# A change to a kernel

A Trainium2 kernel in raw Bass. Each change is traced through the code before it is run; then its result is given, and at the end why.

## The inputs

From the reference program:

~~~python
kernel_name = 'mk_conv_preact_d1_conv_nchw512_r4_39bca0'
_drawn_inputs = setup_inputs
def setup_inputs(seed: int=0):
    np.random.seed(seed)
    _w = jnp.asarray
    def _rec_inputs():
        import jax
        import jax.numpy as jnp
        _gk = jax.random.key(seed)
        x = -0.000125 + 0.9999 * jax.random.normal(jax.random.fold_in(_gk, 1), (4, 128, 32, 32), jnp.float32)
        return x
    x = _rec_inputs()
    def _L0_conv_setup():
        import jax, jax.numpy as jnp
        import numpy as np
        WS = 2
        NH = 8
        def window_attn(x, Wqkv, bqkv, scale, ws=WS, nh=NH):
            B, H, W, C = x.shape
            hg, wg = (H // ws, W // ws)
            hd = C // nh
            xw = x.reshape(B, hg, ws, wg, ws, C).transpose(0, 1, 3, 2, 4, 5)
            qkv = (xw @ Wqkv + bqkv).reshape(B, hg * wg, ws * ws, 3, nh, hd)
            q, k, v = jnp.transpose(qkv, (3, 0, 1, 4, 2, 5))
            attn = jax.nn.softmax(jnp.einsum('bgnqd,bgnkd->bgnqk', q, k) * scale, axis=-1)
            o = jnp.einsum('bgnqk,bgnkd->bgnqd', attn, v)
            o = o.transpose(0, 1, 3, 2, 4).reshape(B, hg, wg, ws, ws, C)
            return o.transpose(0, 1, 3, 2, 4, 5).reshape(B, H, W, C)
        key = jax.random.key(seed)
        k1, k2, k3, k4, k5 = jax.random.split(key, 5)
        B, C, H, W = (4, 128, 32, 32)
        x = jax.random.normal(k1, (B, C, H, W), dtype=jnp.float32)
        Wqkv = jax.random.normal(k2, (C, 3 * C), dtype=jnp.float32) * 0.02
        bqkv = jax.random.normal(k3, (3 * C,), dtype=jnp.float32) * 0.02
        Wproj = jax.random.normal(k4, (C, C), dtype=jnp.float32) * 0.02
        bproj = jax.random.normal(k5, (C,), dtype=jnp.float32) * 0.02
        return {'x': x, 'Wqkv': Wqkv, 'bqkv': bqkv, 'Wproj': Wproj, 'bproj': bproj}
    _L0_conv_all = _L0_conv_setup()
    _L0_conv_in = {k: v for k, v in _L0_conv_all.items() if k in ('Wqkv', 'bqkv', 'Wproj', 'bproj')}
    del _L0_conv_all
    return {'x': x, 'L0_conv_Wqkv': _L0_conv_in['Wqkv'], 'L0_conv_bqkv': _L0_conv_in['bqkv'], 'L0_conv_Wproj': _L0_conv_in['Wproj'], 'L0_conv_bproj': _L0_conv_in['bproj']}
def setup_inputs(seed=0):
    import zlib
    import numpy as np
    out = dict(_drawn_inputs(seed))
    spreads = {}
    factors = {'L0_conv_bproj': 2.777}
    for name, (base, spread) in spreads.items():
        noise = np.random.default_rng([zlib.crc32(name.encode()), seed]).standard_normal(out[name].shape)
        drawn = base * np.exp(spread * noise) if base else spread * noise
        out[name] = jnp.asarray(drawn.astype(out[name].dtype))
    for name, factor in factors.items():
        out[name] = (out[name] * factor).astype(out[name].dtype)
    return out
~~~

## The kernel

This version passes the check below. Parts that the changes do not touch are left out, as marked.

~~~python
from contextlib import ExitStack
import numpy as np
import concourse.bass as bass
from concourse import mybir
ALU = mybir.AluOpType
ACT = mybir.ActivationFunctionType
AX = mybir.AxisListType
F32 = mybir.dt.float32
BF16 = mybir.dt.bfloat16
B, C, H, W = 4, 128, 32, 32
PIX = H * W
P = 128
K = PIX // P
HEADS = 8
HD = C // HEADS
GROUP = 4
EPS = 1e-5
WIN = 4
TILE_W = 128
PAIRS = WIN * WIN
NS = PAIRS * HEADS
SCALE = HD ** -0.5
DVE_QUERIES = 3
POOL_QUERIES = WIN - DVE_QUERIES
VBUF = 3
HALVES = 2
CH = C // HALVES
TOK = CH * K
PH, PW = H // 2, W // 2
KL = PH * PW // P
TILES = [(0, 0), (0, 1), (None, 0), (1, 0), (1, 1), (2, 0), (None, 1), (2, 1), (3, 0), (3, 1)]
N = len(TILES)
POOLED = [n for n, t in enumerate(TILES) if t[0] is None]
FULL = [n for n, t in enumerate(TILES) if t[0] is not None]
STATS = [(0, 1), (1, 1), (2, 2)]
LAST = B - 1
STEPS = range(-1, N + 1)
EARLY = {2: [("xt", 2, 0)], 3: [("lt", 1)], 5: [("xt", 3, 0)]}
MID = {0: [("xt", 1, 0)], 2: [("xt", 2, 1)], 5: [("xt", 3, 1)]}
LATE = {-1: [("lt", 0)], 0: [("mean", 2), ("xt", 1, 1), ("var", 2)],
        3: [("out", 0, 0)], 4: [("out", 0, 1)], 5: [("out", 1, 0)], 6: [("out", 1, 1)],
        8: [("out", 2, 0), ("out", 2, 1)], 9: [("begin", LAST, 0), ("begin", LAST, 1)],
        10: [("end", LAST, 0), ("end", LAST, 1)]}
WARM = (12, 2, 8, 0, 4)
PROLOGUE = [("mean", 0), ("var", 0), ("xt", 0, 0), ("xt", 0, 1), ("mean", 1), ("var", 1)]
JOBS = PROLOGUE + [j for s in STEPS for part in (EARLY, MID, LATE) for j in part.get(s, [])]
NORMAL_STEP = {2: [2], 3: [3]}
def jobs_of(kinds):
    return [j for j in JOBS if j[0] in kinds]
def resize_blocks():
    def blur(n, front):
        m = np.zeros((n, n))
        for i in range(n):
            other = (i - 1 if i else 1) if front else (i + 1 if i < n - 1 else n - 2)
            m[i, i] += 0.5
            m[i, other] += 0.5
        return m
    def double(n):
        m = np.zeros((2 * n, n))
        for i in range(n):
            m[2 * i, i] += 0.75
            m[2 * i, max(i - 1, 0)] += 0.25
            m[2 * i + 1, i] += 0.75
            m[2 * i + 1, min(i + 1, n - 1)] += 0.25
        return m
    up_y, up_x = double(PH), double(PW)
    r = np.kron(up_y @ blur(PH, True), up_x) + np.kron(up_y, up_x @ blur(PW, False))
    r = r.T.reshape(KL, P, K, P)
    used = [(k, l) for k in range(K) for l in range(KL) if r[l, :, k].any()]
    return used, np.stack([r[l, :, k] for k, l in used], 1).astype(np.float32)
def halved_scores(n):
    return n > 0
def halved_values(n):
    return n < N - 1
BLOCKS, RESIZE = resize_blocks()
def conv_attention_kernel(nc, x, w_qkv, b_qkv, w_proj, b_proj, resize, out):
    x_dram = x.rearrange("b c h w -> b c (h w)")
    out_dram = out.rearrange("b f h w -> b f (h w)")
    with ExitStack() as ctx:
        def sb(name, shape, dt=F32):
            return ctx.enter_context(nc.sbuf_tensor(name, shape, dt))
        def psum(name):
            return ctx.enter_context(nc.psum_tensor(name, [P, 512], F32))
        def sem(name):
            return ctx.enter_context(nc.semaphore(name))
        ident = sb("ident", [P, P])
# ... lines 87 to 92 left out
        mixer = sb("mixer", [P, P])
        wqk_mix = sb("wqk_mix", [P, 2, C])
        wp_sb = sb("wp_sb", [P, C])
        resize_sb = sb("resize_sb", [P, len(BLOCKS), P])
        bias3 = sb("bias3", [3, 2 * C])
        minus = sb("minus", [3, 2])
        part = sb("part", [3, 2, 2 * C], BF16)
        rest = sb("rest", [3, 2 * C])
        bias_qk = sb("bias_qk", [3, 2 * C], BF16)
        bias_v = sb("bias_v", [P, 1])
        bias_p = sb("bias_p", [P, 1])
# ... lines 104 to 114 left out
        xt = sb("xt", [P, B, K * C])
        lt = sb("lt", [P, 2, 2 * KL * C])
# ... lines 117 to 129 left out
        q_ps = [psum("q_ps0"), psum("q_ps1")]
        k_ps = psum("k_ps")
        v_ps = psum("v_ps")
        sm_ps = [psum("sm_ps0"), psum("sm_ps1")]
        ot_ps = psum("ot_ps")
        job_ps = psum("job_ps")
        ST, SC, PR = slice(0, TILE_W), slice(TILE_W, TILE_W + NS), slice(2 * NS, 3 * NS)
        x0_rest = sem("x0_rest")
        x_loaded = [sem(f"x_loaded{b}") for b in range(B)]
        w_loaded, bias_loaded, bv_loaded, bp_loaded, wp_loaded, resize_loaded, mix_made = (
            sem("w_loaded"), sem("bias_loaded"), sem("bv_loaded"), sem("bp_loaded"), sem("wp_loaded"),
            sem("resize_loaded"), sem("mix_made"))
        out_stored = sem("out_stored")
        consts_set, consts_made = sem("consts_set"), sem("consts_made")
        minus_made, bias_step, bias_made = sem("minus_made"), sem("bias_step"), sem("bias_made")
        wqk_made = sem("wqk_made")
        mixer_made = sem("mixer_made")
# ... lines 147 to 150 left out
        k_made, q_made, kq_out, v_made, v_out = sem("k_made"), sem("q_made"), sem("kq_out"), sem("v_made"), sem("v_out")
# ... lines 152 to 157 left out
        job_made, job_act, job_dve = sem("job_made"), sem("job_act"), sem("job_dve")
        OUT_FIRST = jobs_of(("out",))[0]
        ACT_JOBS = jobs_of(("xt", "lt"))
        DVE_JOBS = jobs_of(("mean", "var", "out", "begin", "end"))
        def bank(job):
            if job in ACT_JOBS:
                return ot_ps if job == ("xt", 0, 1) else v_ps
            if job == ("out", LAST - 1, 1):
                return k_ps
            return {("begin", 0): v_ps, ("begin", 1): q_ps[0], ("end", 0): v_ps, ("end", 1): q_ps[0]}.get(
                (job[0], job[-1]), job_ps)
        def job_read(eng, job):
            if job in ACT_JOBS:
                eng.wait_ge(job_act, ACT_JOBS.index(job) + 1)
            else:
                eng.wait_ge(job_dve, DVE_JOBS.index(job) + 1)
        xt_view = xt[:, :, :].rearrange("f b (r s T w) -> f b r s T w", r=2, s=2, T=2)
        xt_side = xt[:, :, :].rearrange("f b (r s m) -> f b s r m", r=2, s=2)
        ot_full = ot_ps[:, :].rearrange("f (k2 s i r c4) -> f s r i k2 c4", k2=4, s=2, i=8, r=2)
        ident_full = ident[:, :].rearrange("p (a b c) -> p a b c", a=8, b=4)
        ident_chan = ident[:, :].rearrange("p (a b c) -> p a b c", a=16, b=2)
        lt_view = lt[:, :, :].rearrange("f g (r s w) -> f g r s w", r=2, s=2)
        job_pool = v_ps[:, :].rearrange("f (r s b i j) -> f b s i r j", r=2, s=2, b=2, i=8)
        ot_pool = ot_ps[:, :].rearrange("f (b s i r j) -> f s r b i j", b=2, s=2, i=8, r=2)
        ident_pool = ident[:, :].rearrange("p (a b c) -> p a b c", a=2, b=8)
        ident_pchan = ident[:, :].rearrange("p (a b c) -> p a b c", a=8, b=2)
        def plain(t, b, y):
            return t[:, b, :].rearrange("c (r y x z) -> c y r x z", y=2, x=PW, z=2)[:, y]
        def mixed(t, b, y):
            return t[:, b, :].rearrange("c (r x y z) -> c y r x z", x=PW, y=2, z=2)[:, y]
        def tokens(n, r, s):
            b, half = TILES[n]
            return lt_view[:, half, r, s] if b is None else xt_view[:, b, r, s, half]
        def query_key_operands(n, query, queries, i):
            to = qk[:, n % 2, :].rearrange("w (d q k h) -> w q k d h", d=HD, q=WIN, k=WIN)[:, query]
            q = queries[:, i * C:(i + 1) * C].rearrange("w (d h) -> w d h", d=HD).unsqueeze(1)
            keys = k_sb[:, n % 2, :].rearrange("w (k d h) -> w k d h", k=WIN, d=HD)
            return to, q.broadcast_to([P, WIN, HD, HEADS]), keys
        block = ctx.enter_context(nc.Block())
        @block.sync
        def _(sp):
            for i in range(2):
                sp.dma_start(x_sb[:, 0, i * 512:(i + 1) * 512], x_dram[0, :, i * 512:(i + 1) * 512]).then_inc(
                    x_loaded[0] if i == 0 else x0_rest, 16)
            for b in range(1, B):
                sp.dma_start(x_sb[:, b, :], x_dram[b]).then_inc(x_loaded[b], 16)
            for b in range(B - 1):
                sp.wait_ge(job_dve, DVE_JOBS.index(("out", b, 1)) + 1)
                sp.dma_start(out_dram[b], out_sb[:, b, :]).then_inc(out_stored, 16)
            for t, job in enumerate((("begin", LAST, 1), ("end", LAST, 1))):
                sp.wait_ge(job_dve, DVE_JOBS.index(job) + 1)
                sp.dma_start(out_dram[LAST, :, t * TOK:(t + 1) * TOK],
                             out_sb[:, LAST, t * TOK:(t + 1) * TOK]).then_inc(out_stored, 16)
            sp.wait_ge(out_stored, 16 * (B + 1))
        @block.gpsimd
        def _(pool):
            nc.gpsimd.memset(ident[:, :], 0.0).then_inc(consts_set, 1)
            nc.gpsimd.memset(group_mean[:, :], 1.0 / GROUP).then_inc(consts_set, 1)
            nc.gpsimd.memset(half_pow[:, :], -0.5).then_inc(consts_set, 1)
            nc.gpsimd.memset(ones3[:, :], 1.0).then_inc(consts_set, 1)
            nc.gpsimd.memset(minus[:, :], -1.0).then_inc(consts_set, 1)
            pool.wait_ge(consts_set, 5)
            nc.gpsimd.affine_select(out=minus[:, :], in_=minus[:, :], compare_op=ALU.is_gt, fill=0.0, base=0,
                                    pattern=[[-1, 2]], channel_multiplier=1).then_inc(minus_made, 1)
            nc.gpsimd.affine_select(out=ident[:, :], in_=ident[:, :], compare_op=ALU.not_equal, fill=1.0, base=0,
                                    pattern=[[-1, P]], channel_multiplier=1).then_inc(consts_made, 1)
            pool.wait_ge(consts_made, 1)
            for a in range(2):
                at = slice(a * P // 2, (a + 1) * P // 2)
                nc.gpsimd.tensor_copy(mixer[:, at].rearrange("p (x y z) -> p x y z", x=PW, y=2),
                                      ident[:, at].rearrange("p (y x z) -> p x y z", y=2, x=PW)).then_inc(mixer_made, 1)
            gm = group_mean[:, :].rearrange("p (g c) -> p g c", c=GROUP)
            nc.gpsimd.affine_select(out=gm, in_=gm, compare_op=ALU.is_ge, fill=0.0, base=0,
                                    pattern=[[-GROUP, P // GROUP], [0, GROUP]],
                                    channel_multiplier=1).then_inc(consts_set, 1)
            pool.wait_ge(consts_set, 6)
            nc.gpsimd.affine_select(out=gm, in_=gm, compare_op=ALU.is_ge, fill=0.0, base=GROUP - 1,
                                    pattern=[[GROUP, P // GROUP], [0, GROUP]],
                                    channel_multiplier=-1).then_inc(consts_made, 1)
            def inverse_std(g):
                b0, nb = STATS[g]
                pool.wait_ge(job_dve, DVE_JOBS.index(("var", g)) + 1)
                if g == 2:
                    pool.wait_ge(neg_done, 1)
                nc.gpsimd.tensor_tensor(rstd[:, b0:b0 + nb], gvar[:, b0:b0 + nb], half_pow[:, b0:b0 + nb],
                                        ALU.pow).then_inc(rstd_done, 1)
                if g == 2:
                    pool.wait_ge(rstd_done, g + 1)
                    nc.gpsimd.tensor_tensor(offset[:, b0:b0 + nb], neg_mean[:, b0:b0 + nb], rstd[:, b0:b0 + nb],
                                            ALU.mult).then_inc(offset_done, 1)
            def query_key(n):
                pool.wait_ge(kq_out, 2 * (n + 1))
                if n >= 2:
                    pool.wait_ge(st_made, n - 1)
                for i in range(POOL_QUERIES):
                    ins = nc.gpsimd.tensor_tensor(*query_key_operands(n, DVE_QUERIES + i, q_sb[:, n % 2, :], i),
                                                  ALU.mult)
                ins.then_inc(qk_pool, 1)
            def halve_scores(n):
                if not halved_scores(n):
                    return
                pool.wait_ge(qk_dve, n + 1)
                pool.wait_ge(qk_pool, n + 1)
                low, high = qk[:, n % 2, 0:HD // 2 * NS], qk[:, n % 2, HD // 2 * NS:]
                nc.gpsimd.tensor_tensor(low, low, high, ALU.add).then_inc(qk_halved, 1)
            def halve_values(n):
                if not halved_values(n):
                    return
                pool.wait_ge(pv_dve, n + 1)
                v = pv[:, n % 2, :].rearrange("w (q two kf) -> w q two kf", q=WIN, two=2)
                nc.gpsimd.tensor_tensor(v[:, :, 0], v[:, :, 0], v[:, :, 1], ALU.add).then_inc(pv_halved, 1)
            inverse_std(0)
            inverse_std(1)
# ... lines 271 to 278 left out
                if s >= 0:
                    halve_values(s)
        @block.scalar
        def _(act):
            act.dma_start(bias3[:, :], b_qkv[0:2 * C].unsqueeze(0).broadcast_to([3, 2 * C])).then_inc(bias_loaded, 16)
            act.dma_start(w_sb[:, :], w_qkv).then_inc(w_loaded, 16)
            act.dma_start(bias_v[:, :], b_qkv[2 * C:3 * C].rearrange("(p a) -> p a", a=1)).then_inc(bv_loaded, 16)
            act.dma_start(bias_p[:, :], b_proj.rearrange("(p a) -> p a", a=1)).then_inc(bp_loaded, 16)
            act.dma_start(wp_sb[:, :], w_proj).then_inc(wp_loaded, 16)
            act.dma_start(resize_sb[:, :, :], resize).then_inc(resize_loaded, 16)
            for to, w, done, count in ((wqk_mix, k_ps, mix_made, 1), (wqk, w_sb, w_loaded, 16)):
                act.wait_ge(done, count)
                for a in range(2):
                    nc.scalar.copy(to[:, a, :].rearrange("c (d h) -> c d h", d=HD),
                                   w[:, a * C:(a + 1) * C].rearrange("c (h d) -> c d h", h=HEADS)).then_inc(wqk_made, 1)
                if w is k_ps:
                    nc.scalar.copy(wv_mix[:, :], w[:, 2 * C:3 * C]).then_inc(wqk_made, 1)
            def read_job(job):
                act.wait_ge(job_made, JOBS.index(job) + 1)
                if job[0] == "xt":
                    _, b, side = job
                    nc.scalar.copy(xt_side[:, b, side], bank(job)[:, :].rearrange("f (r m) -> f r m", r=2)
                                   ).then_inc(job_act, 1)
                else:
                    nc.scalar.mul(lt[:, job[1], :], bank(job)[:, :], 0.25).then_inc(job_act, 1)
            def normalise(b):
                act.wait_ge(rstd_done, 3)
                act.wait_ge(offset_done, 1)
                for y in range(2):
                    nc.scalar.activation(mixed(xn, b, y), plain(x_sb, b, y), ACT.Identity, bias=offset[:, b:b + 1],
                                         scale=rstd[:, b:b + 1]).then_inc(xn_act, 1)
            def queries_keys_out(n):
                act.wait_ge(k_made, n + 1)
                if n >= 2:
                    act.wait_ge(qk_dve, n - 1)
                    act.wait_ge(qk_pool, n - 1)
                nc.scalar.copy(k_sb[:, n % 2, :], k_ps[:, :]).then_inc(kq_out, 1)
                act.wait_ge(q_made, n + 1)
                nc.scalar.copy(q_sb[:, n % 2, :], q_ps[n % 2][:, DVE_QUERIES * C:]).then_inc(kq_out, 1)
            def values_out(n):
                act.wait_ge(v_made, n + 1)
                if n >= VBUF:
                    act.wait_ge(pv_dve, n - VBUF + 1)
                nc.scalar.copy(v_sb[:, n % VBUF, :], v_ps[:, :]).then_inc(v_out, 1)
            def scores_t_out(n):
                act.wait_ge(st_made, n + 1)
                if n >= 2:
                    act.wait_ge(s_made, n - 1)
                nc.scalar.copy(st_sb[:, n % 2, :], sm_ps[n % 2][:, ST]).then_inc(st_out, 1)
            def exponent(n):
                act.wait_ge(shift_done, n + 1)
                if n >= 2:
                    act.wait_ge(prob_done, n - 1)
                nc.scalar.activation(expd[:, n % 2, :], shifted[:, n % 2, :], ACT.Exp, scale=SCALE).then_inc(exp_done, 1)
            def attention_out(n):
                act.wait_ge(ot_made, n + 1)
                nc.scalar.activation(ot[:, n, :], ot_ps[:, :], ACT.Identity, bias=bias_v[:, 0:1]).then_inc(ot_out, 1)
            for job in PROLOGUE:
                if job in ACT_JOBS:
                    read_job(job)
            act.wait_ge(bv_loaded, 16)
            queries_keys_out(0)
            values_out(0)
            for s in STEPS:
                if 0 <= s < N:
                    exponent(s)
                for b in NORMAL_STEP.get(s, []):
                    normalise(b)
                if s + 2 < N:
                    queries_keys_out(s + 2)
                if 0 <= s - 1:
                    attention_out(s - 1)
                for job in EARLY.get(s, []):
                    read_job(job)
                if 0 <= s + 1 < N:
                    scores_t_out(s + 1)
                if s + 2 < N:
                    values_out(s + 2)
                for job in MID.get(s, []) + LATE.get(s, []):
                    if job in ACT_JOBS:
                        read_job(job)
        @block.vector
        def _(dve):
            def split_bias():
                dve.wait_ge(bias_loaded, 16)
                dve.wait_ge(minus_made, 1)
                nc.vector.tensor_copy(part[:, 0, :], bias3[:, :]).then_inc(bias_step, 1)
                dve.wait_ge(bias_step, 1)
                nc.vector.scalar_tensor_tensor(out=rest[:, :], in0=part[:, 0, :], scalar=minus[:, 0:1], in1=bias3[:, :],
                                               op0=ALU.mult, op1=ALU.add).then_inc(bias_step, 1)
                dve.wait_ge(bias_step, 2)
                nc.vector.tensor_copy(part[:, 1, :], rest[:, :]).then_inc(bias_step, 1)
                dve.wait_ge(bias_step, 3)
                order = "p (h d) -> p d h"
                for a in range(2):
                    at = slice(a * C, (a + 1) * C)
                    nc.vector.scalar_tensor_tensor(
                        out=bias_qk[:, at].rearrange("p (d h) -> p d h", d=HD),
                        in0=part[:, 1, at].rearrange(order, h=HEADS), scalar=minus[:, 1:2],
                        in1=rest[:, at].rearrange(order, h=HEADS), op0=ALU.mult, op1=ALU.add).then_inc(bias_made, 1)
            def batch_stats(g):
                b0, nb = STATS[g]
                for b in range(b0, b0 + nb):
                    dve.wait_ge(x_loaded[b], 16)
                    for i in range(2):
                        if b == 0 and i == 1:
                            dve.wait_ge(x0_rest, 16)
                        nc.vector.bn_stats(bn[:, b, i, :], x_sb[:, b, i * 512:(i + 1) * 512]).then_inc(bn_done, 1)
                for b in range(b0, b0 + nb):
                    dve.wait_ge(bn_done, 2 * (b + 1))
                    nc.vector.bn_aggr(mv[:, b, :], bn[:, b, :, :].rearrange("p i s -> p (i s)")).then_inc(mv_done, 1)
            def spread(g):
                b0, nb = STATS[g]
                bs = slice(b0, b0 + nb)
                dve.wait_ge(job_made, JOBS.index(("mean", g)) + 1)
                dve.wait_ge(mv_done, b0 + nb)
                m = job_ps[:, 0:2 * nb].rearrange("p (b s) -> p b s", s=2)
                nc.vector.tensor_tensor(dev[:, bs], mv[:, bs, 0], m[:, :, 0], ALU.subtract).then_inc(dev_done, 1)
                if g == 2:
                    nc.vector.tensor_scalar(neg_mean[:, bs], m[:, :, 0], -1.0, None, ALU.mult).then_inc(neg_done, 1)
                nc.vector.tensor_copy(gstat[:, bs, :], m).then_inc(job_dve, 1)
                dve.wait_ge(dev_done, g + 1)
                nc.vector.tensor_tensor(dev2[:, bs], dev[:, bs], dev[:, bs], ALU.mult).then_inc(dev2_done, 1)
            def variance(g):
                b0, nb = STATS[g]
                bs = slice(b0, b0 + nb)
                dve.wait_ge(job_made, JOBS.index(("var", g)) + 1)
                dve.wait_ge(job_dve, DVE_JOBS.index(("mean", g)) + 1)
                nc.vector.scalar_tensor_tensor(out=gvar[:, bs], in0=job_ps[:, 0:nb], scalar=EPS, in1=gstat[:, bs, 1],
                                               op0=ALU.add, op1=ALU.add).then_inc(job_dve, 1)
            def normalise(b):
                dve.wait_ge(rstd_done, 1 + min(b, 2))
                for y in range(2):
                    nc.vector.tensor_scalar(mixed(xn, b, y), plain(x_sb, b, y), gstat[:, b, 0:1], rstd[:, b:b + 1],
                                            ALU.subtract, ALU.mult).then_inc(xn_dve, 1)
            def query_key(n, queries):
                dve.wait_ge(kq_out, 2 * (n + 1))
                if n >= 2:
                    dve.wait_ge(st_made, n - 1)
                for i in queries:
                    ins = nc.vector.tensor_tensor(*query_key_operands(n, i, q_ps[n % 2][:, :], i), ALU.mult)
                if queries[-1] == DVE_QUERIES - 1:
                    ins.then_inc(qk_dve, 1)
            def by_key(ap):
                return ap.rearrange("w (q k h) -> w q k h", q=WIN, k=WIN)
            def by_head(ap):
                return ap.rearrange("w (q h) -> w q h", q=WIN)
            def shift(n):
                dve.wait_ge(s_made, n + 1)
                sc = sm_ps[n % 2][:, SC]
                nc.vector.tensor_reduce(by_head(row_max[:, n % 2, :]),
                                        sc.rearrange("w (q k h) -> w q h k", q=WIN, k=WIN), AX.X,
                                        ALU.max).then_inc(max_done, 1)
                dve.wait_ge(max_done, n + 1)
                if n >= 2:
                    dve.wait_ge(exp_done, n - 1)
                nc.vector.tensor_tensor(by_key(shifted[:, n % 2, :]), by_key(sc),
                                        by_head(row_max[:, n % 2, :]).unsqueeze(2).broadcast_to([P, WIN, WIN, HEADS]),
                                        ALU.subtract).then_inc(shift_done, 1)
            def divide(n):
                dve.wait_ge(exp_done, n + 1)
                e = expd[:, n % 2, :]
                nc.vector.tensor_reduce(by_head(denom[:, n % 2, :]),
                                        e.rearrange("w (q k h) -> w q h k", q=WIN, k=WIN), AX.X,
                                        ALU.add).then_inc(denom_done, 1)
                dve.wait_ge(denom_done, n + 1)
                nc.vector.reciprocal(inv[:, n % 2, :], denom[:, n % 2, :]).then_inc(inv_done, 1)
                dve.wait_ge(inv_done, n + 1)
                nc.vector.tensor_tensor(by_key(sm_ps[n % 2][:, PR]), by_key(e),
                                        by_head(inv[:, n % 2, :]).unsqueeze(2).broadcast_to([P, WIN, WIN, HEADS]),
                                        ALU.mult).then_inc(prob_done, 1)
            def prob_value(n):
                dve.wait_ge(prob_done, n + 1)
                dve.wait_ge(v_out, n + 1)
                if n >= 2:
                    dve.wait_ge(ot_made, n - 1)
                shape = [P, WIN, WIN * HEADS, HD]
                p = sm_ps[n % 2][:, PR].rearrange("w (q kh) -> w q kh", q=WIN)
                v = v_sb[:, n % VBUF, :].rearrange("w (kh d) -> w kh d", d=HD)
                nc.vector.tensor_tensor(pv[:, n % 2, :].rearrange("w (q kh d) -> w q kh d", q=WIN, d=HD),
                                        p.unsqueeze(3).broadcast_to(shape), v.unsqueeze(1).broadcast_to(shape),
                                        ALU.mult).then_inc(pv_dve, 1)
            def result(job):
                kind, b, half = job
                cs = {"out": slice(0, C), "begin": slice(0, CH), "end": slice(CH, C)}[kind]
                ks = slice(half * K // 2, (half + 1) * K // 2)
                dve.wait_ge(job_made, JOBS.index(job) + 1)
                nc.vector.scalar_tensor_tensor(
                    out=out_sb[:, b, :].rearrange("f (c k) -> f c k", k=K)[:, cs, ks],
                    in0=bank(job)[:, :].rearrange("f (k c) -> f c k", c=C)[:, cs], scalar=bias_p[:, 0:1],
                    in1=x_sb[:, b, :].rearrange("f (c k) -> f c k", k=K)[:, cs, ks],
                    op0=ALU.add, op1=ALU.add).then_inc(job_dve, 1)
            def results(s):
                for job in LATE.get(s, []):
                    if job[0] in ("out", "begin", "end"):
                        result(job)
            batch_stats(0)
            spread(0)
            variance(0)
            normalise(0)
            split_bias()
            batch_stats(1)
            spread(1)
            variance(1)
            query_key(0, (0, 1, 2))
            normalise(1)
            dve.wait_ge(bp_loaded, 16)
            for s in range(N + 1):
                if s + 1 < N:
# ... lines 488 to 490 left out
                if s == 1:
                    spread(2)
                if s < N:
                    shift(s)
                if s + 1 < N:
                    query_key(s + 1, (2,))
                if s == 1:
                    variance(2)
                if s < N:
                    divide(s)
                    prob_value(s)
                results(s - 1)
            results(N)
        @block.tensor
        def _(pe):
            def job_begins(job):
                earlier = [j for j in JOBS[:JOBS.index(job)] if bank(j) is bank(job)]
                if earlier:
                    job_read(pe, earlier[-1])
            def do_job(job, values_before=0):
                job_begins(job)
                if values_before and bank(job) is v_ps:
                    pe.wait_ge(v_out, values_before)
                kind = job[0]
                if kind == "mean":
                    b0, nb = STATS[job[1]]
                    pe.wait_ge(mv_done, b0 + nb)
                    ins = nc.tensor.matmul(job_ps[:, 0:2 * nb], group_mean[:, :],
                                           mv[:, b0:b0 + nb, :].rearrange("p b s -> p (b s)"), start=True, stop=True)
                elif kind == "var":
                    b0, nb = STATS[job[1]]
                    pe.wait_ge(dev2_done, job[1] + 1)
                    ins = nc.tensor.matmul(job_ps[:, 0:nb], group_mean[:, :], dev2[:, b0:b0 + nb], start=True,
                                           stop=True)
                elif kind == "xt":
                    _, b, side = job
                    if b < 2:
                        pe.wait_ge(xn_dve, 2 * (b + 1))
                    else:
                        pe.wait_ge(xn_act, 2 * (b - 1))
                    to = bank(job)[:, :].rearrange("f (r n k2 c4) -> f k2 n r c4", r=2, n=16, k2=4)
                    for i in range(4):
                        k = 2 * i + side
                        ins = nc.tensor.matmul(to[:, i], xn[:, b, k * P:(k + 1) * P], ident_chan,
                                               is_transpose=True, start=True, stop=True, skip_group_check=True)
                elif kind == "lt":
                    g = job[1]
                    pe.wait_ge(xn_act if g else xn_dve, 4)
                    for i in range(2):
                        rows = xn[:, 2 * g + i, :].rearrange("c (k m j) -> c k j m", k=KL, j=4)
                        for k in range(KL):
                            for j in range(4):
                                ins = nc.tensor.matmul(job_pool[:, i, k], rows[:, k, j], ident_pchan, is_transpose=True,
                                                       start=(j == 0), stop=(j == 3), skip_group_check=True)
                else:
                    _, b, half = job
                    low = POOLED[b // 2]
                    tiles = [TILES.index((b, t)) for t in range(HALVES)]
                    if kind != "end":
                        blocks = [i for i, (k, _) in enumerate(BLOCKS) if k // (K // 2) == half]
                        pe.wait_ge(ot_out, low + 1)
                        for i in blocks:
                            k, l = BLOCKS[i]
                            at = (k - half * K // 2) * C
                            low_ot = ot[:, low, :].rearrange("f (b l c) -> f b l c", b=2, l=KL)[:, b % 2, l]
                            ins = nc.tensor.matmul(bank(job)[:, at:at + C], resize_sb[:, i, :], low_ot,
                                                   start=(i == blocks[0]), stop=True, skip_group_check=True)
                    for t in {"out": (0, 1), "begin": (0,), "end": (1,)}[kind]:
                        pe.wait_ge(ot_out, tiles[t] + 1)
                        ins = nc.tensor.matmul(
                            bank(job)[:, :].rearrange("f (k t c) -> f t k c", t=HALVES, c=CH)[:, t], wp_sb[:, :],
                            ot[:, tiles[t], :].rearrange("f (h k c) -> f h k c", h=2, c=CH)[:, half],
                            start=False, stop=True, skip_group_check=True)
                ins.then_inc(job_made, 1)
            def queries_keys(n, job_between=None):
                if n >= 2:
                    pe.wait_ge(qk_dve, n - 1)
                if n >= 1:
                    pe.wait_ge(kq_out, 2 * n)
                b, half = TILES[n]
                if b is None:
                    pe.wait_ge(job_act, ACT_JOBS.index(("lt", half)) + 1)
                weights = wqk if b is None else wqk_mix
                for a, to, made in ((1, k_ps, k_made), (0, q_ps[n % 2], q_made)):
                    if a == 0 and job_between:
                        do_job(job_between)
                    nc.tensor.matmul(to[:, :].rearrange("w (q f) -> w q f", q=WIN), ones3[:, :],
                                     bias_qk[:, a * C:(a + 1) * C].unsqueeze(1).broadcast_to([3, WIN, C]),
                                     start=True, stop=True, skip_group_check=True)
                    for s in range(2):
                        if b is not None and a == 1:
                            pe.wait_ge(job_act, ACT_JOBS.index(("xt", b, s)) + 1)
                        for r in range(2):
                            at = (2 * r + s) * C
                            ins = nc.tensor.matmul(to[:, at:at + C], tokens(n, r, s), weights[:, a, :], start=False,
                                                   stop=True, skip_group_check=True)
                    ins.then_inc(made, 1)
            def values(n, jobs_before):
                if n >= 1:
                    pe.wait_ge(v_out, n)
                if jobs_before:
                    pe.wait_ge(job_act, jobs_before)
                for r in range(2):
                    for s in range(2):
                        at = (2 * r + s) * C
                        weights = w_sb[:, 2 * C:3 * C] if TILES[n][0] is None else wv_mix[:, :]
                        ins = nc.tensor.matmul(v_ps[:, at:at + C], tokens(n, r, s), weights,
                                               start=True, stop=True, skip_group_check=True)
                ins.then_inc(v_made, 1)
            def sum_scores(n):
                if halved_scores(n):
                    pe.wait_ge(qk_halved, sum(map(halved_scores, range(n + 1))))
                else:
                    pe.wait_ge(qk_dve, n + 1)
                    pe.wait_ge(qk_pool, n + 1)
                terms = HD // 2 if halved_scores(n) else HD
                if n >= 2:
                    pe.wait_ge(pv_dve, n - 1)
                for d in range(terms):
                    ins = nc.tensor.matmul(sm_ps[n % 2][:, ST], qk[:, n % 2, d * NS:(d + 1) * NS], ident[:, :], is_transpose=True,
                                           start=(d == 0), stop=(d == terms - 1))
                ins.then_inc(st_made, 1)
            def turn_scores(n):
                pe.wait_ge(st_out, n + 1)
                nc.tensor.transpose(sm_ps[n % 2][:, SC], st_sb[:, n % 2, :], ident[:, :]).then_inc(s_made, 1)
            def sum_values(n):
                if halved_values(n):
# ... lines 618 to 625 left out
                for r in range(2):
                    for s in range(2):
                        for k in range(terms):
                            ins = nc.tensor.matmul(dst[:, s, r], pv_n[:, 2 * r + s, k], eye, is_transpose=True,
                                                   start=(k == 0), stop=(k == terms - 1), skip_group_check=True)
                ins.then_inc(ot_made, 1)
            def keep_warm(n):
                for _ in range(n):
                    nc.tensor.transpose(sm_ps[1][:, ST], ident[:, :], ident[:, :])
            pe.wait_ge(consts_made, 2)
            for n, job in enumerate(PROLOGUE[:4]):
                if n == 1:
                    pe.wait_ge(mixer_made, 2)
                    pe.wait_ge(w_loaded, 16)
                    nc.tensor.matmul(k_ps[:, 0:3 * C], mixer[:, :], w_sb[:, :], start=True, stop=True).then_inc(mix_made, 1)
                keep_warm(WARM[n])
                do_job(job)
            pe.wait_ge(wqk_made, 3)
            pe.wait_ge(bias_made, 2)
            keep_warm(WARM[4])
            queries_keys(0, PROLOGUE[4])
            do_job(PROLOGUE[5])
            values(0, 0)
            turned = 2
            for s in STEPS:
                if s + 2 < N:
                    queries_keys(s + 2)
                if 0 <= s - 1:
                    sum_values(s - 1)
                for job in EARLY.get(s, []):
                    do_job(job, min(s + 2, N))
                if 0 <= s + 1 < N:
                    sum_scores(s + 1)
                turned += sum(job in ACT_JOBS for job in EARLY.get(s, []))
                if s + 2 < N:
                    values(s + 2, turned)
                for job in MID.get(s, []):
                    do_job(job, min(s + 3, N))
                if 0 <= s + 1 < N:
                    turn_scores(s + 1)
                for job in LATE.get(s, []):
                    if job == OUT_FIRST:
                        pe.wait_ge(wp_loaded, 16)
                        pe.wait_ge(resize_loaded, 16)
                    do_job(job, min(s + 3, N))
                turned += sum(job in ACT_JOBS for job in MID.get(s, []) + LATE.get(s, []))
def kernel(**inputs):
    import concourse.bacc as bacc
    from concourse.bass_utils import run_bass_kernel_spmd
    nc = bacc.Bacc("TRN2", target_bir_lowering=False, num_devices=1)
    names = ["x", "L0_conv_Wqkv", "L0_conv_bqkv", "L0_conv_Wproj", "L0_conv_bproj"]
    arrays = {f"in_{name}": np.ascontiguousarray(inputs[name]) for name in names}
    arrays["in_resize"] = RESIZE
    args = [nc.dram_tensor(name, a.shape, F32, kind="ExternalInput").ap() for name, a in arrays.items()]
    args.append(nc.dram_tensor("out_0", (B, C, H, W), F32, kind="ExternalOutput").ap())
    conv_attention_kernel(nc, *args)
    r = run_bass_kernel_spmd(nc, [arrays], core_ids=[0])
    return r.results[0]["out_0"]
~~~

## The check

Each version is built for the chip and then run in the instruction-level simulator with its race detector on. The run must end, and the outputs must be finite and agree with the reference within bounds. A version can fail by a data race, a semaphore race, a deadlock, NaN or inf, wrong values, a read of memory that it has not written, or a refusal by the build. The simulator fills memory that was never written with NaN and refuses most reads of bytes that still belong to an earlier tile.

## Change 1, to the kernel above

~~~diff
--- before.py
+++ after.py
@@ -35,11 +35,11 @@
 STATS = [(0, 1), (1, 1), (2, 2)]
 LAST = B - 1
 STEPS = range(-1, N + 1)
-EARLY = {2: [("xt", 2, 0)], 3: [("lt", 1)], 5: [("xt", 3, 0)]}
-MID = {0: [("xt", 1, 0)], 2: [("xt", 2, 1)], 5: [("xt", 3, 1)]}
-LATE = {-1: [("lt", 0)], 0: [("mean", 2), ("xt", 1, 1), ("var", 2)],
-        3: [("out", 0, 0)], 4: [("out", 0, 1)], 5: [("out", 1, 0)], 6: [("out", 1, 1)],
-        8: [("out", 2, 0), ("out", 2, 1)], 9: [("begin", LAST, 0), ("begin", LAST, 1)],
+EARLY = {2: [("xt", 2, 0)], 3: [("lt", 1)], 5: [("xt", 3, 0)], 8: [("low", LAST, 1)]}
+MID = {}
+LATE = {-1: [("lt", 0)], 0: [("mean", 2), ("xt", 1, 0), ("xt", 1, 1), ("var", 2)], 2: [("xt", 2, 1)],
+        3: [("out", 0, 0)], 4: [("out", 0, 1)], 5: [("xt", 3, 1), ("out", 1, 0)], 6: [("out", 1, 1)], 7: [("low", LAST, 0)],
+        8: [("out", 2, 0)], 9: [("out", 2, 1), ("begin", LAST, 0), ("begin", LAST, 1)],
         10: [("end", LAST, 0), ("end", LAST, 1)]}
 WARM = (12, 2, 8, 0, 4)
 PROLOGUE = [("mean", 0), ("var", 0), ("xt", 0, 0), ("xt", 0, 1), ("mean", 1), ("var", 1)]
@@ -69,7 +69,7 @@
     used = [(k, l) for k in range(K) for l in range(KL) if r[l, :, k].any()]
     return used, np.stack([r[l, :, k] for k, l in used], 1).astype(np.float32)
 def halved_scores(n):
-    return n > 0
+    return 0 < n < N - 1
 def halved_values(n):
     return n < N - 1
 BLOCKS, RESIZE = resize_blocks()
@@ -161,11 +161,12 @@
         DVE_JOBS = jobs_of(("mean", "var", "out", "begin", "end"))
         def bank(job):
             if job in ACT_JOBS:
-                return ot_ps if job == ("xt", 0, 1) else v_ps
+                return ot_ps if job in (("xt", 0, 1), ("lt", 0), ("xt", 1, 1)) else v_ps
             if job == ("out", LAST - 1, 1):
                 return k_ps
-            return {("begin", 0): v_ps, ("begin", 1): q_ps[0], ("end", 0): v_ps, ("end", 1): q_ps[0]}.get(
-                (job[0], job[-1]), job_ps)
+            if job[0] in ("low", "begin", "end"):
+                return v_ps if job[2] else q_ps[0]
+            return job_ps
         def job_read(eng, job):
             if job in ACT_JOBS:
                 eng.wait_ge(job_act, ACT_JOBS.index(job) + 1)
@@ -201,6 +202,10 @@
                     x_loaded[0] if i == 0 else x0_rest, 16)
             for b in range(1, B):
                 sp.dma_start(x_sb[:, b, :], x_dram[b]).then_inc(x_loaded[b], 16)
+            sp.dma_start(bias_v[:, :], b_qkv[2 * C:3 * C].rearrange("(p a) -> p a", a=1)).then_inc(bv_loaded, 16)
+            sp.dma_start(bias_p[:, :], b_proj.rearrange("(p a) -> p a", a=1)).then_inc(bp_loaded, 16)
+            sp.dma_start(wp_sb[:, :], w_proj).then_inc(wp_loaded, 16)
+            sp.dma_start(resize_sb[:, :, :], resize).then_inc(resize_loaded, 16)
             for b in range(B - 1):
                 sp.wait_ge(job_dve, DVE_JOBS.index(("out", b, 1)) + 1)
                 sp.dma_start(out_dram[b], out_sb[:, b, :]).then_inc(out_stored, 16)
@@ -221,11 +226,6 @@
                                     pattern=[[-1, 2]], channel_multiplier=1).then_inc(minus_made, 1)
             nc.gpsimd.affine_select(out=ident[:, :], in_=ident[:, :], compare_op=ALU.not_equal, fill=1.0, base=0,
                                     pattern=[[-1, P]], channel_multiplier=1).then_inc(consts_made, 1)
-            pool.wait_ge(consts_made, 1)
-            for a in range(2):
-                at = slice(a * P // 2, (a + 1) * P // 2)
-                nc.gpsimd.tensor_copy(mixer[:, at].rearrange("p (x y z) -> p x y z", x=PW, y=2),
-                                      ident[:, at].rearrange("p (y x z) -> p x y z", y=2, x=PW)).then_inc(mixer_made, 1)
             gm = group_mean[:, :].rearrange("p (g c) -> p g c", c=GROUP)
             nc.gpsimd.affine_select(out=gm, in_=gm, compare_op=ALU.is_ge, fill=0.0, base=0,
                                     pattern=[[-GROUP, P // GROUP], [0, GROUP]],
@@ -234,6 +234,11 @@
             nc.gpsimd.affine_select(out=gm, in_=gm, compare_op=ALU.is_ge, fill=0.0, base=GROUP - 1,
                                     pattern=[[GROUP, P // GROUP], [0, GROUP]],
                                     channel_multiplier=-1).then_inc(consts_made, 1)
+            pool.wait_ge(consts_made, 1)
+            for a in range(2):
+                at = slice(a * P // 2, (a + 1) * P // 2)
+                nc.gpsimd.tensor_copy(mixer[:, at].rearrange("p (x y z) -> p x y z", x=PW, y=2),
+                                      ident[:, at].rearrange("p (y x z) -> p x y z", y=2, x=PW)).then_inc(mixer_made, 1)
             def inverse_std(g):
                 b0, nb = STATS[g]
                 pool.wait_ge(job_dve, DVE_JOBS.index(("var", g)) + 1)
@@ -282,10 +287,6 @@
         def _(act):
             act.dma_start(bias3[:, :], b_qkv[0:2 * C].unsqueeze(0).broadcast_to([3, 2 * C])).then_inc(bias_loaded, 16)
             act.dma_start(w_sb[:, :], w_qkv).then_inc(w_loaded, 16)
-            act.dma_start(bias_v[:, :], b_qkv[2 * C:3 * C].rearrange("(p a) -> p a", a=1)).then_inc(bv_loaded, 16)
-            act.dma_start(bias_p[:, :], b_proj.rearrange("(p a) -> p a", a=1)).then_inc(bp_loaded, 16)
-            act.dma_start(wp_sb[:, :], w_proj).then_inc(wp_loaded, 16)
-            act.dma_start(resize_sb[:, :, :], resize).then_inc(resize_loaded, 16)
             for to, w, done, count in ((wqk_mix, k_ps, mix_made, 1), (wqk, w_sb, w_loaded, 16)):
                 act.wait_ge(done, count)
                 for a in range(2):
@@ -338,7 +339,6 @@
                     read_job(job)
             act.wait_ge(bv_loaded, 16)
             queries_keys_out(0)
-            values_out(0)
             for s in STEPS:
                 if 0 <= s < N:
                     exponent(s)
@@ -349,9 +349,12 @@
                 if 0 <= s - 1:
                     attention_out(s - 1)
                 for job in EARLY.get(s, []):
-                    read_job(job)
+                    if job in ACT_JOBS:
+                        read_job(job)
                 if 0 <= s + 1 < N:
                     scores_t_out(s + 1)
+                if s == -1:
+                    values_out(0)
                 if s + 2 < N:
                     values_out(s + 2)
                 for job in MID.get(s, []) + LATE.get(s, []):
@@ -359,13 +362,15 @@
                         read_job(job)
         @block.vector
         def _(dve):
-            def split_bias():
-                dve.wait_ge(bias_loaded, 16)
-                dve.wait_ge(minus_made, 1)
-                nc.vector.tensor_copy(part[:, 0, :], bias3[:, :]).then_inc(bias_step, 1)
-                dve.wait_ge(bias_step, 1)
-                nc.vector.scalar_tensor_tensor(out=rest[:, :], in0=part[:, 0, :], scalar=minus[:, 0:1], in1=bias3[:, :],
-                                               op0=ALU.mult, op1=ALU.add).then_inc(bias_step, 1)
+            def split_bias(part_of):
+                if part_of == 0:
+                    dve.wait_ge(bias_loaded, 16)
+                    dve.wait_ge(minus_made, 1)
+                    nc.vector.tensor_copy(part[:, 0, :], bias3[:, :]).then_inc(bias_step, 1)
+                    dve.wait_ge(bias_step, 1)
+                    nc.vector.scalar_tensor_tensor(out=rest[:, :], in0=part[:, 0, :], scalar=minus[:, 0:1],
+                                                   in1=bias3[:, :], op0=ALU.mult, op1=ALU.add).then_inc(bias_step, 1)
+                    return
                 dve.wait_ge(bias_step, 2)
                 nc.vector.tensor_copy(part[:, 1, :], rest[:, :]).then_inc(bias_step, 1)
                 dve.wait_ge(bias_step, 3)
@@ -376,8 +381,7 @@
                         out=bias_qk[:, at].rearrange("p (d h) -> p d h", d=HD),
                         in0=part[:, 1, at].rearrange(order, h=HEADS), scalar=minus[:, 1:2],
                         in1=rest[:, at].rearrange(order, h=HEADS), op0=ALU.mult, op1=ALU.add).then_inc(bias_made, 1)
-            def batch_stats(g):
-                b0, nb = STATS[g]
+            def batch_stats(b0, nb=1):
                 for b in range(b0, b0 + nb):
                     dve.wait_ge(x_loaded[b], 16)
                     for i in range(2):
@@ -473,10 +477,11 @@
                     if job[0] in ("out", "begin", "end"):
                         result(job)
             batch_stats(0)
+            split_bias(0)
             spread(0)
+            split_bias(1)
             variance(0)
             normalise(0)
-            split_bias()
             batch_stats(1)
             spread(1)
             variance(1)
@@ -494,6 +499,8 @@
                     shift(s)
                 if s + 1 < N:
                     query_key(s + 1, (2,))
+                if s == 0:
+                    batch_stats(3)
                 if s == 1:
                     variance(2)
                 if s < N:
@@ -504,7 +511,7 @@
         @block.tensor
         def _(pe):
             def job_begins(job):
-                earlier = [j for j in JOBS[:JOBS.index(job)] if bank(j) is bank(job)]
+                earlier = [j for j in JOBS[:JOBS.index(job)] if bank(j) is bank(job) and j[0] != "low"]
                 if earlier:
                     job_read(pe, earlier[-1])
             def do_job(job, values_before=0):
@@ -546,7 +553,7 @@
                     _, b, half = job
                     low = POOLED[b // 2]
                     tiles = [TILES.index((b, t)) for t in range(HALVES)]
-                    if kind != "end":
+                    if kind in ("out", "low"):
                         blocks = [i for i, (k, _) in enumerate(BLOCKS) if k // (K // 2) == half]
                         pe.wait_ge(ot_out, low + 1)
                         for i in blocks:
@@ -555,7 +562,7 @@
                             low_ot = ot[:, low, :].rearrange("f (b l c) -> f b l c", b=2, l=KL)[:, b % 2, l]
                             ins = nc.tensor.matmul(bank(job)[:, at:at + C], resize_sb[:, i, :], low_ot,
                                                    start=(i == blocks[0]), stop=True, skip_group_check=True)
-                    for t in {"out": (0, 1), "begin": (0,), "end": (1,)}[kind]:
+                    for t in {"low": (), "out": (0, 1), "begin": (0,), "end": (1,)}[kind]:
                         pe.wait_ge(ot_out, tiles[t] + 1)
                         ins = nc.tensor.matmul(
                             bank(job)[:, :].rearrange("f (k t c) -> f t k c", t=HALVES, c=CH)[:, t], wp_sb[:, :],
@@ -632,20 +639,22 @@
             def keep_warm(n):
                 for _ in range(n):
                     nc.tensor.transpose(sm_ps[1][:, ST], ident[:, :], ident[:, :])
+            pe.wait_ge(consts_made, 1)
+            keep_warm(WARM[0])
             pe.wait_ge(consts_made, 2)
             for n, job in enumerate(PROLOGUE[:4]):
                 if n == 1:
                     pe.wait_ge(mixer_made, 2)
                     pe.wait_ge(w_loaded, 16)
                     nc.tensor.matmul(k_ps[:, 0:3 * C], mixer[:, :], w_sb[:, :], start=True, stop=True).then_inc(mix_made, 1)
-                keep_warm(WARM[n])
+                if n:
+                    keep_warm(WARM[n])
                 do_job(job)
             pe.wait_ge(wqk_made, 3)
             pe.wait_ge(bias_made, 2)
             keep_warm(WARM[4])
             queries_keys(0, PROLOGUE[4])
             do_job(PROLOGUE[5])
-            values(0, 0)
             turned = 2
             for s in STEPS:
                 if s + 2 < N:
@@ -657,8 +666,10 @@
                 if 0 <= s + 1 < N:
                     sum_scores(s + 1)
                 turned += sum(job in ACT_JOBS for job in EARLY.get(s, []))
+                if s == -1:
+                    values(0, 0)
                 if s + 2 < N:
-                    values(s + 2, turned)
+                    values(s + 2, turned if s >= 0 else 0)
                 for job in MID.get(s, []):
                     do_job(job, min(s + 3, N))
                 if 0 <= s + 1 < N:
~~~

### Trace

1. Hunks in order.
- Schedule: `("xt",1,0)`, `("xt",2,1)`, `("xt",3,1)` move to LATE, new `low` jobs appear at steps 7 and 8, and `("out",2,1)` moves to 9.
- `halved_scores(9)` becomes false.
- `bank`: `("lt",0)` and `("xt",1,1)` go to `ot_ps`; low/begin/end use `v_ps` (half 1) or `q_ps[0]` (half 0).
- Four loads move from the ACT queue to the SP queue.
- Pool: the mixer copies move behind both `group_mean` selects.
- ACT: `values_out(0)` moves into step -1, and EARLY is filtered by `ACT_JOBS`.
- DVE: `split_bias` is cut in two, `batch_stats` takes a batch number, and `batch_stats(3)` runs at step 0.
- PE: `job_begins` ignores low, the resize matmuls run for out and low, warm-up starts at `consts_made` 1, and `values(0, 0)` moves after `sum_scores(0)`.

2. Job order. JOBS is rebuilt from the tables, and PE walks EARLY, MID, LATE as JOBS does. EARLY[8] gives `("low",3,1)` after LATE[7]'s `("low",3,0)`. Low increments `job_made` and has an index in JOBS, so counts stay aligned. It is in neither ACT_JOBS nor DVE_JOBS, and the ACT filter skips it.

3. Early warm-up. `keep_warm(12)` reads `ident` after `consts_made >= 1`. Could the `group_mean` increment meet that wait first? The `ident` select is issued first, and the second `gm` select is held by `pool.wait_ge(consts_set, 6)`. That wait covers the first `gm` select, which stands after `ident`. Each Q7 core takes Pool instructions in order, and an instruction completes only when all eight cores have finished, so `ident` has completed by then. `sm_ps[1]` has no other user yet. The mixer copies still wait for `consts_made` 1, and PE still waits for `mixer_made` 2.

4. Split bias. Part 0 takes `bias_step` to 2; part 1 waits for 2, then 3, and makes `bias_made` 2. PE's prologue needs `mean 0` from DVE first, and `spread(0)` needs only PE's first job. Nothing in part 0 waits for PE, so there is no cycle.

5. Statistics. `batch_stats(0)` and `(1)` cover one batch each. The call for batch 2 would stand in the left-out lines 488-490, so only `batch_stats(3)` can be read here. It brings `mv_done` to 4 provided batch 2 was handled, and PE's `mean 2` waits for 4.

6. Moved `values(0,0)`, step -1. PE runs `queries_keys(1)` (`kq_out` 2), `sum_scores(0)` (`qk_dve` 1, `qk_pool` 1), then `values(0,0)`, then `values(1,0)` with `pe.wait_ge(v_out, 1)`. ACT runs `queries_keys_out(1)`, `scores_t_out(0)`, `values_out(0)`, `values_out(1)`. The orders match, so there is no deadlock. Was `("xt",0,0)` read out of `v_ps` before `values(0,0)`? `queries_keys(0)` waited for both xt reads, so yes.

7. `("lt", 0)` at LATE[-1]. PE has just issued `values(1)`, whose last matmul makes `v_made` 2, then `turn_scores(0)`, which waits only for `st_out` 1. Next comes `do_job(("lt",0), 2)`. `job_begins` finds `("xt",0,1)` in `ot_ps` and waits for `job_act` 2. The guard is `if values_before and bank(job) is v_ps:`; the bank is now `ot_ps`, so the wait for `v_out` 2 is skipped. Only `xn_dve` 4 remains.

8. Where does the job write? The lt branch, which the diff leaves alone, writes `job_pool[:, i, k]`, and `job_pool = v_ps[:, :].rearrange(...)`. So 16 transposes go into `v_ps`, not `ot_ps`. Does anything order them after ACT's `nc.scalar.copy(v_sb[:, 1, :], v_ps[:, :])`? That copy starts after `v_made` 2, and its only signal is `v_out` 2. PE's waits between are `st_out` 1, signalled before `values_out(0)` on ACT; `job_act` 2, from the prologue; and `xn_dve` 4, from DVE. DVE's `normalise(1)` waits for `rstd_done`, not for ACT's copy. None covers it. PE writes and ACT reads the same 2 KiB bank on all quadrants with no order. The Trainium skill's PSUM page makes TensorE write against ScalarE read in one bank × quadrant a collision, so the column layout cannot save it.

9. Its second effect: ACT's `read_job(("lt",0))` scales `bank(job)`, now `ot_ps`. Those bytes are still the transposes of `("xt",0,1)`, which are finite. `lt[:, 0]` would therefore hold the wrong pixels, and tile 2's queries, keys and values with it. This is a certain value fault, met after step 8's overlap. `("lt",1)` still has bank `v_ps`, and its write and read agree.

10. `("xt",1,1)` in `ot_ps`: its branch writes through `bank(job)`, so it lands where ACT reads. `sum_values(0)` at step 1 is partly left out, but `queries_keys(3)` just before it waits for `job_act` of `("xt",1,1)`, which closes the reuse.

11. The low jobs. `("low",3,0)` writes `q_ps[0]` at step 7: `sum_scores(8)` needed `qk_halved`, behind `qk_dve` 9, and `queries_keys(9)` needed `kq_out` 18, so tile 8's readers are done. `("low",3,1)` waits for `v_out` 10. Both need `ot_out` 7, available after tile 6. Begin adds with `start=False` onto bits low set; end waits for begin's DVE read of the same bank. `("out",2,1)` in `k_ps` follows `sum_scores(9)`, whose `qk_pool` 10 implies `kq_out` 20.

12. `sum_scores(9)` waits for `qk_dve` 10 and `qk_pool` 10 and sums 16 terms; Pool skips that halving, so counts agree. The moved loads keep their semaphores and increments of 16.

13. Weighing: the unordered pair in `v_ps` at step -1 is independent of timing and comes before the wrong `lt[:, 0]` can reach an output. With the race detector on, the forecast is a data race between PE's lt transposes and ACT's `values_out(1)`; wrong values rank second.

Verdict before the run: it fails with a data race (chance of passing: 3 in 100).

### Result

The version failed with a data race.

~~~text
PsumBankConflict: PSUM bank conflict (core 0): Activation READ(v_ps) and the earlier PE WRITE(v_ps) both use PSUM bank 3, partitions 0-31, and nothing orders them: the earlier instruction is PE instruction #100 and engine Activation is only synchronized with PE instructions through #83.
Prior Instruction I-794 :  PE Matmult out=[dt.float32@v_ps_set+192:[[512, 128], [8, 8], [256, 2], [1, 8]]] in=[dt.float32@ident_set:[[128, 128], [1, 128]], dt.float32@xn_set+1539:[[4096, 128], [4, 128]]] start_tensor_calc=False stop_tensor_calc=True is_transpose=True tile_size=(128, 128) tile_position=(0, 0)  update:S[job_made]++1
Current Instruction I-198 : ACT TensorCopy wait:S[v_made]>=2 out=[dt.float32@v_sb_set+512:[[1536, 128], [1, 512]]] in=[dt.float32@v_ps_set:[[512, 128], [1, 512]]]  update:S[v_out]++1
~~~

## Trying a fix

Steps 7 and 8 found this: `v_ps_set+192`, with `job_made`, is the last `("lt", 0)` transpose, still written through `job_pool`; the waiting read for `v_made` 2 is ACT's `values_out(1)`. The repair must send the write to `bank(job)`, which also mends step 9's wrong read.

~~~diff
--- before.py
+++ after.py
@@ -544,9 +544,10 @@
                     g = job[1]
                     pe.wait_ge(xn_act if g else xn_dve, 4)
+                    pool_to = bank(job)[:, :].rearrange("f (r s b i j) -> f b s i r j", r=2, s=2, b=2, i=8)
                     for i in range(2):
                         rows = xn[:, 2 * g + i, :].rearrange("c (k m j) -> c k j m", k=KL, j=4)
                         for k in range(KL):
                             for j in range(4):
-                                ins = nc.tensor.matmul(job_pool[:, i, k], rows[:, k, j], ident_pchan, is_transpose=True,
+                                ins = nc.tensor.matmul(pool_to[:, i, k], rows[:, k, j], ident_pchan, is_transpose=True,
                                                        start=(j == 0), stop=(j == 3), skip_group_check=True)
                 else:
~~~

`("lt", 0)` now fills `ot_ps` after `job_act` 2, and ACT scales that same bank; `("lt", 1)` keeps `v_ps` and its `v_out` wait. `("xt", 1, 1)` waits for `job_act` 3 before reusing `ot_ps`, and `queries_keys(3)` waits for its read before `sum_values(0)`. The layout and counts stay. The remaining risk is a fault hidden later, in the low jobs or in the left-out lines, and it looks small. Chance of passing: 90 in 100.

The patched version passed the check.

The patched version was not run on a chip; in the simulator it ends without the conflict and with values within bounds. The patch cures the fault: both lt writes now follow `bank(job)`, so the change keeps `("lt", 0)` in `ot_ps` and no wait is added. The try says that the repair must send the write to `bank(job)`, which is too strict: giving `("lt", 0)` the bank `v_ps` again would also restore its wait for `v_out` and let its write and read agree, but it would take back that part of the change. The `job_pool` definition stays, unused in the printed lines. No run tested a hunk of the change alone.

## Why change 1 failed

The deciding rule comes from the message and from the Trainium skill's PSUM page: a TensorE write and a ScalarE read must not use one bank × quadrant at once. Before the change `bank` gave `v_ps` for this job, so the guard in `do_job` applied its wait for `v_out`. An overlap on a chip raises `PSUM_COLLISION` and spoils data.

The trace in hindsight. The forecast was right, by the real cause. Step 8 decided it, with step 7's skipped wait. Rechecked and holding: 16 transposes, `job_act` 2, `kq_out` 18 and 20, `ot_out` 7, `v_out` 10. Step 5 leaves the batch 2 statistics to left-out lines; step 10 touches `sum_values`, partly left out, but closes on a printed wait. Step 9's second fault is real in the code, though the failing run stopped before showing it; the patched version lacks it, since write and read use the same bank. Its pass agrees with steps 10 to 12, but only in the simulator.

To carry over. When a change moves a job to another PSUM bank through a lookup, check that every writer, reader and conditional wait uses that lookup, and look for a precomputed view that still names the old bank.
